# A change to a kernel

A Trainium2 kernel in raw Bass. Each change is traced through the code before it is run; then its result is given, and at the end why.

## The inputs

The reference program's inputs, by name, type and shape:

~~~text
x: float32 [2, 512, 1024]
ctx_4096: float32 [2, 1024, 1024]
fside_BxSxS_0: float32 [2, 512, 512]
L1_xattn_W1: float32 [6, 6]
L1_xattn_g1: float32 [6]
L1_xattn_b1: float32 [6]
L1_xattn_W2: float32 [3, 6]
L1_xattn_g2: float32 [3]
L1_xattn_b2: float32 [3]
L1_xattn_W3: float32 [1, 3]
L1_xattn_g3: float32 [1]
L1_xattn_b3: float32 [1]
~~~

## The kernel

This version passes the check below. Parts that the changes do not touch are left out, as marked.

~~~python
from contextlib import ExitStack
import numpy as np
import concourse.bass as bass
from concourse import mybir
F32 = mybir.dt.float32
F32R = mybir.dt.float32r
BF16 = mybir.dt.bfloat16
U32 = mybir.dt.uint32
ALU = mybir.AluOpType
ACT = mybir.ActivationFunctionType
AX_X = mybir.AxisListType.X
P = 128
# ... lines 13 to 23 left out
def build(nc, x, ctx, fside, W1, g1, b1, W2, g2, b2, W3, g3, b3, out):
    B, C, N = x.shape
# ... lines 26 to 29 left out
    TILES = B * NT
    NH = N // HALF
    AB = N // P
    CH = 4
    CHUNKS = TILES // CH
# ... lines 35 to 38 left out
    U = TILES * K1
# ... lines 40 to 45 left out
    with ExitStack() as st:
        def sb(name, shape, dt):
            return st.enter_context(nc.sbuf_tensor(name, shape, dt))
        def sem(name):
            return st.enter_context(nc.semaphore(name))
# ... lines 51 to 64 left out
        part = sb("part", [P, 1], F32)
# ... lines 66 to 69 left out
        idx = sb("idx", [P, TILES, KP], U32)
        own = sb("own", [P, 3, TILES], F32)
# ... lines 72 to 74 left out
        a_row = sb("a_row", [P, P], BF16)
# ... lines 76 to 80 left out
        a_rows = nc.dram_tensor("a_rows", [CHUNKS, P, P], BF16, kind="Internal").ap()
        att_d = nc.dram_tensor("att_d", [CHUNKS, P, NG * HALF], F32, kind="Internal").ap()
# ... lines 83 to 99 left out
        NB = 7
        KH = K1 // 2
        near = scratch[:, 0:3 * U].rearrange("p (j t k) -> p j t k", j=3, t=TILES)
        oh_r = scratch[:, 1440:1500].bitcast(BF16).rearrange("p (k r) -> p k r", k=KH)
        r_all = scratch[:, 1500:1756].bitcast(BF16).rearrange("p (t k) -> p t k", t=TILES)
# ... lines 105 to 107 left out
        bc = [scratch[:, 2372 + 960 * i:3332 + 960 * i].bitcast(BF16) for i in range(3)]             + [more[:, i, 0:960].bitcast(BF16) for i in range(4)]
        att32 = scratch[:, 2400:2912].rearrange("p (t k) -> p t k", t=TILES)
# ... lines 110 to 158 left out
        s_v = sem("scores_ready")
        s_add = [sem(f"squares_added{i}") for i in range(2)]
        s_top = sem("topk_step")
        s_near = sem("nearest_removed")
        s_sel = sem("selection_done")
        s_adj = sem("adj_ready")
        s_diag = sem("adj_diagonal_ready")
        s_adjT = sem("adj_transposed")
        s_nbr = sem("nbr_ready")
        s_x = [sem(f"x_loaded{i}") for i in range(3)]
        s_p32 = sem("p_ready")
        s_p0 = sem("p_high_ready")
        s_p1 = sem("p_low_ready")
        s_wm = sem("wp_done")
        s_yh = sem("y_high_ready")
        s_yl = sem("y_low_ready")
        s_m = sem("agg_done")
        s_xu = sem("x_updated")
        s_link = sem("dve_link")
        s_af = sem("a_index_ready")
        s_aT = sem("a_index_transposed")
# ... lines 180 to 186 stand in the diff
        s_mlp = sem("mlp_to_act")
        s_act = sem("act_to_mlp")
        s_bnin = sem("bn_partial_ready")
        s_bnps = sem("bn_summed")
        s_att = sem("att_ready")
        s_scT = sem("att_transposed")
        s_sct = sem("att_columns_copied")
        s_h12 = sem("att_high_rounded")
        s_attq = sem("att_parts_ready")
        s_st = [sem(f"spread_stored{i}") for i in range(2)]
        s_back = [sem(f"attention{c}_loaded") for c in range(CHUNKS)]
        s_oa = sem("a_onehot_ready")
        s_eq = sem("r_onehot_ready")
        s_mv = sem("weighted_onehot_ready")
        s_iota = sem("repeated_iotas_ready")
        s_sc = sem("spread_done")
        s_scc = sem("spread_copied")
        s_xT = sem("xT_done")
        s_xTh = sem("xT_high_ready")
        s_xTl = sem("xT_low_ready")
        s_f = sem("attended")
        s_fo = sem("result_ready")
        s_out = sem("out_stored")
        MLP = {e: n + 1 for n, e in enumerate(
            ("sqrt", "atan", "bn1s", "bn1a", "bn2s", "bn2a", "bn3s", "bn3a", "exp"))}
        DONE = {"sqrt": 1, "atan": 2, "bn1s": 3, "bn1a": 9, "bn2s": 10, "bn2a": 13, "bn3s": 14, "bn3a": 15,
                "exp": 16}
        STEPS = 3 * (KP // 8) - 1
        STEP_LIST = [(T, n) for n in range(3, STEPS) for T in (6, 7)] \
            + [(T, n) for Q in range(NT, TILES, 2) for n in range(3) for T in (Q, Q + 1)] \
# ... lines 217 to 229 stand in the diff
        S_END = 2 * (16 * ITS - S0)
        TAIL = 4
        QUARTER = NG // 4
        FREE_AT = [max(1, 2 * (16 * (ITS - 1) - S0 + 1)), S_END + 1, S_END + 4 * TAIL + 2, S_END + 8 * TAIL + 1]
        LOAD_AT = {}
        for c in range(CHUNKS):
            for j in range(4):
                q = max(NG * c + QUARTER * (j + 1) + 1, FREE_AT[c] + 2 * j)
                LOAD_AT.setdefault(min(q, CHUNKS * NG - 1), []).append((c, j))
        block = st.enter_context(nc.Block())
        def tail_groups(i):
# ... lines 241 to 248 stand in the diff
                if b:
                    if k < 2:
                        sp.wait_ge(s_sq, k + 1)
                        sp.wait_ge(s_pl0, k + 1)
                    else:
                        sp.wait_ge(s_add[k % 2], k // 2)
                sp.dma_start(stage[k], ctx[b, k * P:(k + 1) * P, :]).then_inc(s_stage[k], 16)
            for k in range(KT):
                load_stage(0, k)
            for i in (1, 0):
                sp.dma_start(w_raw[i], fside[i].rearrange("(t p) c -> p t c", p=P)).then_inc(s_w[i], 16)
            for k in range(KT):
                load_stage(1, k)
            off = 0
            for w in (W1, g1, b1, W2, g2, b2, W3, g3, b3):
                n = int(np.prod(w.shape))
                flat = w.rearrange("a b -> (a b)") if len(w.shape) == 2 else w
                sp.dma_start(prm[:, off:off + n], flat.unsqueeze(0).to_broadcast([P, n])).then_inc(s_prm, 16)
                off += n
            for b in range(B):
                for j in range(3):
                    sp.dma_start(tab[:, b, j, :], ctx[b, 2 - j, :].rearrange("(a r) -> a r", r=AB)) \
                        .then_inc(s_prm, 16)
                    sp.dma_start(own[:, j, b * NT:(b + 1) * NT],
                                 ctx[b, 2 - j, :].rearrange("(t p) -> p t", p=P),
                                 allow_slow_non_contiguous=True).then_inc(s_prm, 16)
            sp.wait_ge(s_wh, CT)
            sp.wait_ge(s_wl, CT)
            sp.dma_start(w1_keep, w_flat.bitcast(F32)).then_inc(s_wkeep, 16)
            sp.wait_ge(s_add[0], KT // 2 - 1 + KT - 3)
            for hf in range(NH):
                cols = slice(hf * HALF, (hf + 1) * HALF)
                sp.dma_start(X[:, 0, :, cols],
                             x[0].rearrange("(t p) n -> p t n", p=P)[:, :, cols]).then_inc(s_x[hf], 16)
            sp.wait_ge(s_add[0], KT // 2 - 1 + KT - 1)
            sp.wait_ge(s_v, TILES - 1)
            sp.wait_ge(s_p1, 2 * CT)
# ... lines 286 to 301 stand in the diff
                    sp.dma_start(bc[u % NB],
                                 a_rows[c, k:k + KH, :].rearrange("k n -> (k n)").unsqueeze(0)
                                 .to_broadcast([P, KH * P])).then_inc(s_bc[u % NB], 16)
            def load_attention(c, j):
                for i in range(2):
                    sp.wait_ge(s_st[i], 16 * (NG * c + QUARTER * (j + 1)) // 2)
                if c < 2:
                    sp.wait_ge(s_m, 2 * CT * (ITS - 1 + c))
                else:
                    sp.wait_ge(s_f, CT * (c - 1))
                cols = slice(QUARTER * HALF * j, QUARTER * HALF * (j + 1))
                sp.dma_start(att_flat[c % 2][:, cols].bitcast(F32), att_d[c][:, cols]).then_inc(s_back[c], 16)
            for q in range(CHUNKS * NG):
                sp.wait_ge(s_scc, q + 1)
                sp.dma_start(att_d[q // NG, :, (q % NG) * HALF:(q % NG + 1) * HALF],
                             spread_s[q % 2]).then_inc(s_st[q % 2], 16)
                for c, j in LOAD_AT.get(q, []):
                    load_attention(c, j)
            for c in range(CHUNKS):
                b, hf = c // NH, c % NH
                for t in range(CT):
                    sp.wait_ge(s_fo, CT * c + t + 1)
                    sp.dma_start(out[b, t * P:(t + 1) * P, hf * HALF:(hf + 1) * HALF],
                                 X[:, b, t, hf * HALF:(hf + 1) * HALF]).then_inc(s_out, 16)
            sp.wait_ge(s_out, 16 * CHUNKS * CT)
        @block.gpsimd
        def _(pool):
# ... lines 329 to 336 left out
            pool.iota(part[:], pattern=[[0, 1]], base=0, channel_multiplier=1,
                      allow_small_or_imprecise_dtypes=True).then_inc(s_const, 1)
            for t in range(CH):
                pool.wait_ge(s_const, 6 + t)
                pool.memset(slot_t[t * KP:(t + 1) * KP, :], float(t)).then_inc(s_const, 1)
            pool.wait_ge(s_const, 6 + CH)
# ... lines 343 to 371 left out
            add_norm(1)
            add_norm(2)
            diagonal(1)
            add_norm(3)
            diagonal(2)
            for k in range(KT):
                low_part(k, 0)
            add_norm(4)
            diagonal(3)
            for k in range(4):
                low_part(k, 1)
            add_norm(5)
            for k in range(1, 4):
                add_square(KT + k)
            diagonal(4)
            add_norm(6)
            for k in range(4, 6):
                add_square(KT + k)
            diagonal(5)
            add_norm(7)
            for k in range(6, KT):
# ... lines 393 to 398 stand in the diff
                pool.tensor_tensor(p_l[:, t, hf * HALF:(hf + 1) * HALF], p32(n),
                                   p_h[:, t, hf * HALF:(hf + 1) * HALF].bitcast(F32),
                                   ALU.subtract).then_inc(s_p1, 1)
            for n in range(CT):
                p_low(n)
            diagonal(6)
            diagonal(7)
            add_norm(11)
            add_norm(12)
            for n in range(CT, 2 * CT):
                p_low(n)
            for T in range(13, TILES):
                add_norm(T)
            for it in range(ITS):
                for s_ in range(16):
# ... lines 414 to 419 stand in the diff
                                  allow_small_or_imprecise_dtypes=True).then_inc(s_iota, 1)
                        pool.iota(iota_k, pattern=[[1, KP]], base=0, channel_multiplier=0,
                                  allow_small_or_imprecise_dtypes=True).then_inc(s_iota, 1)
                    if s_ >= NT and it + 1 < ITS:
                        p_low(2 * CT * (it + 1) + s_ - NT)
        @block.scalar
        def _(act):
            def w_high(n):
                t = n % CT
                act.wait_ge(s_wps, n + 1)
                if n == CT:
                    act.wait_ge(s_wkeep, 16)
                act.copy(wT[:, 0, t, :], w_bank(n)).then_inc(s_wh, 1)
            def high_part(k):
                act.wait_ge(s_stage[k], 16)
                act.copy(pts_h[:, k, :], stage[k]).then_inc(s_ph, 1)
            def high_half(k, hf):
                cols = slice(hf * HALF, (hf + 1) * HALF)
                if hf == 0:
                    act.wait_ge(s_stage[k], 32)
                    act.wait_ge(s_g, 4)
# ... lines 441 to 456 left out
            def norm_out(b):
                for hf in range(NH):
                    act.wait_ge(s_sqmm, NH * b + hf + 1)
                    act.activation(sq_half[b][:, hf * HALF:(hf + 1) * HALF], bank[4 + hf][:], ACT.Copy,
                                   scale=-0.5 * P).then_inc(s_nsq, 1)
            def gram_out(T):
                if T == NT - 1:
                    act.wait_ge(s_kdone, KT)
                else:
                    act.wait_ge(s_g, T + 1 if T < NT else T)
                if T == NT:
                    act.wait_ge(s_wps, 2 * CT)
                for c0, c1, o in PIECES[T % NT]:
                    own0 = max(c0, T % NT * P)
                    act.copy(score[T][:, own0:c1], bank[2 * (T % 2) + o][:, own0 - c0:c1 - c0]).then_inc(s_gc, 1)
            def mirror_out(T):
                b, t = T // NT, T % NT
                if T == NT:
                    act.wait_ge(s_sel, 1)
                    act.wait_ge(s_add[0], KT // 2 - 1 + 2)
                for i, r in enumerate(MIRROR[t]):
                    act.wait_ge(s_turn, mirrors_done(T) - len(MIRROR[t]) + i + 1)
                    group = bank[4 if r[0] < 4 else 5][:].rearrange("p (u n) -> p u n", n=P)[:, r[0] % 4:r[-1] % 4 + 1]
                    tiles = (scores0[:] if b == 0 else score1[r[0] // 4])[:, (r[0] if b == 0 else r[0] % 4):
                                                                         (r[-1] if b == 0 else r[-1] % 4) + 1,
                                                                         t * P:(t + 1) * P]
                    act.copy(tiles, group).then_inc(s_tc, 1)
            def nbr_out(T):
                act.wait_ge(s_adjT, T + 1)
                if T == NT:
                    act.wait_ge(s_sel, NT)
                act.copy(nbr[T // NT][:, :, (T % NT) * P:(T % NT + 1) * P],
                         bank[6 + T % 2][:].bitcast(BF16).rearrange("p (m n) -> p m n", m=NT)) \
                    .then_inc(s_nbr, 1)
            def adjacency(T):
                act.wait_ge(s_near, T + 1)
                if T >= 2:
                    act.wait_ge(s_adjT, T - 1)
                act.activation(adj[:, T % 2, :], score[T] if T else score0, ACT.Relu, bias=minus_one[:, 0:1],
                               scale=2.0 / REMOVED).then_inc(s_adj, 1)
            high_part(0)
            for n in range(1, KT):
                high_part(n)
                square(n - 1)
            square(KT - 1)
            gram_out(0)
            norm_out(0)
            mirror_out(0)
            adjacency(0)
            gram_out(1)
            for n in range(CT):
                w_high(n)
# ... lines 509 to 516 stand in the diff
            mirror_out(3)
            nbr_out(1)
            for k in range(4, KT):
                high_half(k, 0)
            gram_out(4)
            adjacency(2)
            mirror_out(4)
            gram_out(5)
            for n in range(CT, 2 * CT):
# ... lines 526 to 536 stand in the diff
            gram_out(8)
            nbr_out(3)
            for n in range(KT + 4, 2 * KT):
# ... lines 540 to 556 stand in the diff
                act.wait_ge(s_p32, n + 1)
                act.copy(p_h[:, t, hf * HALF:(hf + 1) * HALF], p32(n)).then_inc(s_p0, 1)
            def y_high(g):
                it, m = g // NT, g % NT
                act.wait_ge(s_wm, g + 1)
                if m == 0 and it:
                    act.wait_ge(s_m, 2 * CT * it)
                act.copy(y_h[:, m, :], bank[g % 3][:]).then_inc(s_yh, 1)
            def a_row_out(c):
                act.wait_ge(s_aT, c + 1)
                if c:
                    act.wait_ge(s_arow, 16 * c)
                act.copy(a_row[:], bank[6][:, 384:HALF]).then_inc(s_ar, 1)
            def bn_sqrt(ev, n):
                act.wait_ge(s_mlp, MLP[ev])
                act.activation(stat[:, 40:40 + n], stat[:, 34:34 + n], ACT.Sqrt).then_inc(s_act, 1)
            def bn_apply(ev, first, n):
                act.wait_ge(s_mlp, MLP[ev])
                for c in range(n):
                    act.activation(slots(first + c), slots(first + c), ACT.Identity, bias=stat[:, 58 + c:59 + c],
                                   scale=stat[:, 52 + c:53 + c]).then_inc(s_act, 1)
            def side(g):
                for T in ADJ_AT.get(g, ()):
# ... lines 580 to 587 stand in the diff
                for m in NET_AT.get(g, ()):
                    if m == 4:
                        act.wait_ge(s_mlp, MLP["sqrt"])
                        act.activation(slots(6, 2), slots(4, 2), ACT.Sqrt).then_inc(s_act, 1)
                    if m == 10:
                        act.wait_ge(s_mlp, MLP["atan"])
                        act.activation(slots(6, 2), slots(8, 2), ACT.Arctan).then_inc(s_act, 1)
                    if m == 25:
                        bn_sqrt("bn1s", 6)
                    if m == 26:
                        bn_apply("bn1a", 0, 6)
                    if m == 38:
                        bn_sqrt("bn2s", 3)
                    if m == 39:
                        bn_apply("bn2a", 6, 3)
                    if m == 45:
                        bn_sqrt("bn3s", 1)
                    if m == 46:
                        bn_apply("bn3a", 0, 1)
                    if m == 47:
                        act.wait_ge(s_mlp, MLP["exp"])
# ... lines 609 to 611 left out
                if T0 + 2 <= g < T0 + 2 + CHUNKS:
                    round_high(g - T0 - 2)
                if g > S0:
                    spread_out(2 * (g - S0) - 1)
                if g >= 16 * ITS - AB:
                    xT_high(g - 16 * ITS + AB)
            def columns():
                act.wait_ge(s_scT, 1)
                act.copy(aT, bank[6][:].unsqueeze(2).to_broadcast([P, HALF, 2])).then_inc(s_sct, 1)
                act.wait_ge(s_scT, 2)
                act.activation(rT, bank[7][:].unsqueeze(2).to_broadcast([P, HALF, 2]), ACT.Identity,
                               bias=slot_t[:, 0:1]).then_inc(s_sct, 1)
            def round_high(c):
                act.wait_ge(s_scT, 3)
                if c:
                    act.wait_ge(s_attq, c)
                act.copy(att_h12[:], bank[6][:, c * P:(c + 1) * P]).then_inc(s_h12, 1)
            def spread_out(q):
                act.wait_ge(s_sc, q + 1)
                if q >= 2:
                    act.wait_ge(s_st[q % 2], 16 * (q // 2))
                act.copy(spread_s[q % 2].rearrange("p (x n) -> p n x", n=GN),
                         bank[6 + q % 2][:].rearrange("p (n x) -> p n x", n=GN)).then_inc(s_scc, 1)
            def xT_high(n):
# ... lines 636 to 649 stand in the diff
            nbr_out(6)
            nbr_out(7)
            for it in range(ITS):
                for m in range(NT):
                    if 16 * it + m > S0:
                        spread_out(2 * (16 * it + m - S0) - 2)
                    y_high(NT * it + m)
                    side(16 * it + m)
                for j in range(2 * CT):
                    if 16 * it + NT + j > S0:
                        spread_out(2 * (16 * it + NT + j - S0) - 2)
                    if it + 1 < ITS:
                        p_high(2 * CT * (it + 1) + j)
                    side(16 * it + NT + j)
            spread_out(S_END - 2)
            spread_out(S_END - 1)
            for i in range(CHUNKS * CT):
                if i < AB and len(tail_groups(i)) <= 2:
                    xT_high(AB + i)
                for n, q in enumerate(tail_groups(i)):
                    if n == 2 and i < AB:
# ... lines 671 to 673 left out
        def _(dve):
# ... lines 675 to 694 left out
            def select_step(T, n):
# ... lines 696 to 716 left out
                elif n == STEPS - 1:
                    ins.then_inc(s_sel, 1)
# ... lines 719 to 722 left out
            def select(tiles, first=0, end=STEPS):
                for n in range(first, end):
                    for T in tiles:
                        select_step(T, n)
            dve.wait_ge(s_const, 7 + CH)
            for k in range(KT):
                pts_low(k)
                if k >= 3 and k % 2:
                    dve.wait_ge(s_sq, k + 1)
                    if k > 3:
                        dve.wait_ge(s_add[1], k // 2 - 1)
                    dve.tensor_tensor(acc[1], acc[1], stage[k], ALU.add).then_inc(s_add[1], 1)
            for hf in range(NH):
                cols = slice(hf * HALF, (hf + 1) * HALF)
                dve.wait_ge(s_gc, 2)
                dve.wait_ge(s_nsq, hf + 1)
                link(dve.tensor_tensor(score0[:, cols], score[0][:, cols], sq_half[0][:, cols], ALU.add))
            select([0])
            for n in range(CT):
                w_low(n)
            select([1])
            select([2], 0, 6)
            for n in range(CT, 2 * CT):
                w_low(n)
            select([2], 6)
            select([3], 0, 3)
            for k in range(4, KT):
# ... lines 750 to 756 stand in the diff
            link(dve.tensor_copy(tab_p[:, 1], tab_rest[:]))
            link(dve.tensor_tensor(tab_rest[:], tab_rest[:], tab_p[:, 1], ALU.subtract))
            dve.tensor_copy(tab_p[:, 2], tab_rest[:]).then_inc(s_tab, 1)
            def p_make(n):
                it = n // (2 * CT)
                b, hf, t = it % B, (n % (2 * CT)) // CT, n % CT
                if it < B:
                    dve.wait_ge(s_x[hf if it == 0 else 2], 16)
                else:
                    dve.wait_ge(s_xu, 2 * CT * (it - 1))
                if n == 0:
                    dve.wait_ge(s_add[0], KT // 2 - 1 + KT - 1)
                if n == CT + 2:
                    dve.wait_ge(s_sqmm, 2 * NH)
                if it and n % (2 * CT) == 0:
                    dve.wait_ge(s_wm, NT * it)
                if n >= 2 * CT:
                    dve.wait_ge(s_p1, n - 1)
                src = X[:, b, t, hf * HALF:(hf + 1) * HALF]
                dve.scalar_tensor_tensor(p32(n), src, SLOPE0, src, ALU.mult, ALU.max).then_inc(s_p32, 1)
            def y_low(g):
                m = g % NT
                dve.wait_ge(s_yh, g + 1)
                dve.tensor_tensor(y_l[:, m, :], bank[g % 3][:], y_h[:, m, :].bitcast(F32),
                                  ALU.subtract).then_inc(s_yl, 1)
            def x_update(g):
                it, j = g // (2 * CT), g % (2 * CT)
                b, hf, t = it % B, j // CT, j % CT
                dst = X[:, b, t, hf * HALF:(hf + 1) * HALF]
                dve.wait_ge(s_m, g + 1)
                dve.scalar_tensor_tensor(dst, bank[3 + g % 3][:], 1.0 / (K0 + 1.0), dst,
                                         ALU.mult, ALU.add).then_inc(s_xu, 1)
            def index_rows(c):
                src = idx[:, CH * c:CH * (c + 1), :].rearrange("p t k -> p (t k)")
                if c:
                    dve.wait_ge(s_aT, c)
                link(dve.tensor_scalar(i_u, src, 3, None, ALU.logical_shift_right))
                link(dve.tensor_copy(a_f, i_u))
                link(dve.tensor_scalar(i_u, src, AB - 1, None, ALU.bitwise_and))
                dve.tensor_copy(r_all[:, CH * c:CH * (c + 1), :].rearrange("p t k -> p (t k)"), i_u) \
# ... lines 797 to 804 stand in the diff
                link(dve.tensor_tensor(oh_r, r_all[:, T, k0:k0 + KH].unsqueeze(2).to_broadcast([P, KH, AB]),
                                       iota_r[:, 0:AB].unsqueeze(1).to_broadcast([P, KH, AB]), ALU.is_equal))
                dve.wait_ge(s_look, u + 1)
                dve.tensor_tensor(pick, bank[6 + u % 2][:, 0:3 * KH * AB]
                                  .rearrange("p (k j r) -> p k j r", k=KH, j=3),
                                  oh_r.unsqueeze(2).to_broadcast([P, KH, 3, AB]), ALU.mult).then_inc(s_pick, 1)
                dve.wait_ge(s_pick, u + 1)
                link(dve.tensor_reduce(near[:, :, T, k0:k0 + KH], pick.rearrange("p k j r -> p j k r"),
                                       AX_X, ALU.add))
            def tt(o, a, b_, op):
                link(dve.tensor_tensor(o, a, b_, op))
            def ts(o, a, s1, op0, s2=None, op1=None):
                if op1 is None:
                    link(dve.tensor_scalar(o, a, s1, None, op0))
                else:
                    link(dve.tensor_scalar(o, a, s1, s2, op0, op1))
            def stt(o, a, s_, b_, op0, op1):
                link(dve.scalar_tensor_tensor(o, a, s_, b_, op0, op1))
            def mix(first, src, ws, fresh=True):
                for j, a in enumerate(src):
# ... lines 825 to 863 left out
            own_k = own[:].unsqueeze(3).to_broadcast([P, 3, TILES, K1])
            def grid(a):
                return slots(a).rearrange("p (t k) -> p t k", t=TILES)
            def network(n):
# ... lines 868 to 962 left out
                if n == 47:
                    leaky(0, 1, "bn3a")
                    link(dve.tensor_reduce(small[:, 0:TILES], grid(0), AX_X, ALU.max))
                    dve.tensor_tensor(grid(0), grid(0), small[:, 0:TILES].unsqueeze(2)
                                      .to_broadcast([P, TILES, K1]), ALU.subtract).then_inc(s_mlp, 1)
                if n == 48:
                    dve.wait_ge(s_act, DONE["exp"])
                    link(dve.tensor_reduce(small[:, 16:16 + TILES], grid(1), AX_X, ALU.add))
                    link(dve.reciprocal(small[:, 32:32 + TILES], small[:, 16:16 + TILES]))
                    link(dve.memset(att32[:, :, K1:KP], 0.0))
                    tt(att32[:, :, 0:K1], grid(1), small[:, 32:32 + TILES].unsqueeze(2)
                       .to_broadcast([P, TILES, K1]), ALU.mult)
            def index_columns():
# ... lines 976 to 979 left out
                dve.tensor_scalar(r4_all, i_all, float(CH), None, ALU.mult).then_inc(s_att, 1)
# ... lines 981 to 992 left out
            def onehots(q):
                n0 = (q // NG) * P + (q % NG) * GN
                if q == 0:
                    dve.wait_ge(s_sct, 2)
                    dve.wait_ge(s_iota, 2)
                    dve.wait_ge(s_attq, CHUNKS)
                if q >= 2:
                    dve.wait_ge(s_sc, q - 1)
                def against(out, col, row, m):
                    return dve.tensor_tensor(
                        out.rearrange("p n (x y) -> p n x y", y=2),
                        col[:, n0:n0 + GN].unsqueeze(2).to_broadcast([P, GN, m // 2, 2]),
                        row.rearrange("p (x y) -> p x y", y=2).unsqueeze(1).to_broadcast([P, GN, m // 2, 2]),
                        ALU.is_equal)
                against(eq[q % 2], rT, iota_k, KP).then_inc(s_eq, 1)
                against(oa[q % 2], aT, iota_a, P).then_inc(s_oa, 1)
                dve.wait_ge(s_eq, q + 1)
                dve.tensor_tensor(mv[q % 2].rearrange("p n i (x y) -> p n i x y", y=2),
                                  eq[q % 2].rearrange("p n (x y) -> p n x y", y=2).unsqueeze(2)
                                  .to_broadcast([P, GN, 4, KP // 2, 2]),
                                  att_q[:, n0:n0 + GN].unsqueeze(3).to_broadcast([P, GN, 4, KP // 2, 2]),
                                  ALU.mult).then_inc(s_mv, 1)
            def xT_low(n):
                dve.wait_ge(s_xTh, n + 1)
                dve.tensor_tensor(xT[n // AB][:, 1, n % AB, :], bank[n % 2][:],
                                  xT[n // AB][:, 0, n % AB, :].bitcast(F32), ALU.subtract).then_inc(s_xTl, 1)
# ... lines 1019 to 1029 stand in the diff
                for m in NET_AT.get(g, ()):
                    network(m)
                if g == T0 - 1:
                    index_columns()
                if T0 + 3 <= g < T0 + 3 + CHUNKS:
                    att_parts(g - T0 - 3)
                if g >= S0:
                    onehots(2 * (g - S0))
                if g > 16 * ITS - AB:
# ... lines 1039 to 1045 stand in the diff
                for m in range(NT):
                    side(16 * it + m)
                    y_low(NT * it + m)
                    if 16 * it + m >= S0:
                        onehots(2 * (16 * it + m - S0) + 1)
                for j in range(2 * CT):
                    side(16 * it + NT + j)
                    x_update(2 * CT * it + j)
                    if it + 1 < ITS:
                        p_make(2 * CT * (it + 1) + j)
                    if 16 * it + NT + j >= S0:
                        onehots(2 * (16 * it + NT + j - S0) + 1)
            def result(i):
                c, t = i // CT, i % CT
                b, hf = c // NH, c % NH
                dve.wait_ge(s_f, i + 1)
                dst = X[:, b, t, hf * HALF:(hf + 1) * HALF].rearrange("p (t q n) -> p q t n", t=CH, n=GN)
                dve.tensor_tensor(dst, bank[4 + t % 2][:].rearrange("p (q t n) -> p q t n", q=NG, t=CH),
                                  dst, ALU.add).then_inc(s_fo, 1)
            xT_low(AB - 1)
            for i in range(CHUNKS * CT):
# ... lines 1067 to 1076 left out
            result(CHUNKS * CT - 1)
        @block.tensor
        def _(pe):
# ... lines 1080 to 1141 left out
            def gram(T):
                if T >= 2:
                    pe.wait_ge(s_gc, pieces_done(T - 2))
                if T == NT:
                    pe.wait_ge(s_wl, 2 * CT)
                if T == 0:
                    for k in range(KT):
                        for c0, c1, o in PIECES[0]:
                            ready(T, k, c0)
                            mm = product(T, k, c0, c1, o)
                else:
                    for i, (c0, c1, o) in enumerate(PIECES[T % NT]):
                        for k in range(KT):
                            if T == NT:
                                ready(T, k, c0)
                            mm = product(T, k, c0, c1, o)
                            if T == NT - 1:
                                mm.then_inc(s_kdone, 1)
                            if i == 0 and k == 4 and T != NT:
                                turn_blocks(T - 1)
                if T != NT - 1:
                    mm.then_inc(s_g, 1)
            def adj_turn(T):
                pe.wait_ge(s_diag, T + 1)
                if T in (0, 2):
                    pe.wait_ge(s_wl, CT if T == 0 else 2 * CT)
                if T >= 2:
                    pe.wait_ge(s_nbr, T - 1)
                for m in range(NT):
                    mm = pe.transpose(bank[6 + T % 2][:].bitcast(BF16)[:, m * P:(m + 1) * P],
                                      adj[:, T % 2, m * P:(m + 1) * P], ident_b[:])
                mm.then_inc(s_adjT, 1)
            pe.wait_ge(s_const, 7 + CH)
            gram(0)
            norms(0)
# ... lines 1177 to 1184 stand in the diff
            gram(5)
            for n in range(CT, 2 * CT):
                w_turn(n)
            gram(6)
            gram(7)
            adj_turn(2)
            gram(8)
            adj_turn(3)
            gram(9)
            gram(10)
            adj_turn(4)
            gram(11)
            adj_turn(5)
            gram(12)
            norms(1)
            gram(13)
            gram(14)
            gram(15)
            def wp(g):
                it, m = g // NT, g % NT
                if m in (0, NT // 2):
# ... lines 1206 to 1219 left out
            def aggregate(g):
                it, j = g // (2 * CT), g % (2 * CT)
                b, hf, t = it % B, j // CT, j % CT
                if it < B and j == 0:
                    pe.wait_ge(s_nbr, NT * (it + 1))
                if g >= 3:
                    pe.wait_ge(s_xu, g - 2)
                elif g:
                    pe.wait_ge(s_tc, mirrors_done(TILES - 1))
                else:
                    pe.wait_ge(s_gc, pieces_done(TILES - 1))
                for m in range(NT):
                    if j == 0:
                        pe.wait_ge(s_yl, NT * it + m + 1)
                    for part_, y in enumerate((y_h, y_l)):
                        mm = pe.matmul(bank[3 + g % 3][:], y[:, m, t * P:(t + 1) * P],
                                       nbr[b][:, m, hf * HALF:(hf + 1) * HALF],
                                       start=(m == 0 and part_ == 0), stop=(m == NT - 1 and part_ == 1))
                mm.then_inc(s_m, 1)
            def turn_a(c):
                pe.wait_ge(s_af, c + 1)
                if c:
# ... lines 1242 to 1258 stand in the diff
                        mm = pe.matmul(bank[6 + u % 2][:, k * 3 * AB:(k + 1) * 3 * AB],
                                       bc[u % NB][:, k * P:(k + 1) * P],
                                       tab_p[:, i, b].rearrange("p j r -> p (j r)"),
                                       start=(i == 0), stop=(i == 2))
                mm.then_inc(s_look, 1)
            def bn_sum(layer, n):
                pe.wait_ge(s_bnin, layer)
                pe.matmul(bank[7][:, 480:480 + 2 * n], mean_mat[:], stat[:, 0:2 * n],
                          start=True, stop=True).then_inc(s_bnps, 1)
            def side(g):
                if g == 1:
                    adj_turn(6)
# ... lines 1271 to 1278 stand in the diff
                for m in NET_AT.get(g, ()):
                    if m == 24:
                        bn_sum(1, 6)
                    if m == 37:
                        bn_sum(2, 3)
                    if m == 44:
                        bn_sum(3, 1)
                if g == T0 + 1:
                    turn_att()
                if g > S0:
                    spread(2 * (g - S0) - 1)
                if g >= 16 * ITS - AB:
                    turn_x(g - 16 * ITS + AB)
            def turn_att():
                pe.wait_ge(s_att, 1)
                for c in range(CHUNKS):
                    mm = pe.transpose(bank[6][:, c * P:(c + 1) * P], a_all[:, c * P:(c + 1) * P], ident[:])
                mm.then_inc(s_scT, 1)
                for c in range(CHUNKS):
                    mm = pe.transpose(bank[7][:, c * P:(c + 1) * P], r4_all[:, c * P:(c + 1) * P], ident[:])
                mm.then_inc(s_scT, 1)
                pe.wait_ge(s_sct, 1)
                for c in range(CHUNKS):
                    mm = pe.transpose(bank[6][:, c * P:(c + 1) * P],
                                      att32[:, CH * c:CH * (c + 1), :].rearrange("p t k -> p (t k)"), ident[:])
                mm.then_inc(s_scT, 1)
            def spread(q):
                pe.wait_ge(s_oa, q + 1)
                pe.wait_ge(s_mv, q + 1)
                if q == 0:
                    pe.wait_ge(s_attq, CHUNKS)
# ... lines 1310 to 1365 left out
            for i in range(CHUNKS * CT):
# ... lines 1367 to 1383 left out
~~~

## The check

Each version is built for the chip and then run in the instruction-level simulator with its race detector on. The run must end, and the outputs must be finite and agree with the reference within bounds. A version can fail by a data race, a semaphore race, a deadlock, NaN or inf, wrong values, a read of memory that it has not written, or a refusal by the build. The simulator fills memory that was never written with NaN and refuses most reads of bytes that still belong to an earlier tile. The race detector takes semaphore waits and drains, with what follows from them, as order. Queue order serves between TensorE's matmuls and transposes, except in the row-tile case below; on another engine it does not order a compute instruction's write after an earlier compute instruction's read, whatever the distance. It also counts as data races, when nothing orders them, two engines on one PSUM bank and 32-partition quadrant, reads included; two matmuls from different row tiles of one tiling mode into one bank and quadrant; and two Pool instructions in which different Q7 cores both read or both write the same 16 partitions, the cores being counted from each operand's start partition. A wait on an engine's compute instruction covers its earlier compute instructions. Most reads of SBUF or PSUM bytes last written under another tensor's name are refused, padding included.

## Change 1, to the kernel above

~~~diff
--- before.py
+++ after.py
@@ -180,7 +180,7 @@
         s_ar = sem("a_row_ready")
         s_arow = sem("a_rows_stored")
         s_bc = [sem(f"a_broadcast{i}") for i in range(NB)]
-        s_oh = sem("onehot_ready")
+        s_oh = [sem("even_onehot_ready"), sem("odd_onehot_ready")]
         s_look = sem("lookup_done")
         s_pick = sem("lookup_read")
         s_tab = sem("table_ready")
@@ -217,13 +217,14 @@
             + [(T, n) for Q in range(NT, TILES, 2) for n in range(3, STEPS) for T in (Q, Q + 1)]
         SEL_AT = {g: STEP_LIST[2 * g:2 * g + 2] for g in range(len(STEP_LIST) // 2)}
         ADJ_AT = {g: (NT + 2 * i, NT + 2 * i + 1) for i, g in enumerate((11, 14, 17, 20))}
-        R0 = 47
+        ROWS_AT = {36: 0, 39: 1, 42: 2, 52: 3}
+        TURN_AT = {g + 1: c for g, c in ROWS_AT.items()}
         G0 = 52
         M0 = G0 + TILES + 2
-        NET = [(0,), (1,), (2,), (3, 4), ((5, 0),), ((5, 1), (5, 2)), (6,), (7,), (8, (9, 0)), ((9, 1),),
-               ((9, 2), 10), (11,), (12, 13), (14, 15), (16,), (17, 18), (19,), (20, 21), (22,), (24,), (25,), (26,),
-               (27, 28), (29,), (30, 31), (32,), (33, 34), (35,), (37,), (38,), (39,), (40,), (41, 42), (44,), (45,),
-               (46,), (47,), (48,)]
+        NET = [(0,), (1,), (2,), (3, 4), ((5, 0),), ((5, 1),), ((5, 2),), (6,), (7,), (8,), ((9, 0),), ((9, 1),),
+               ((9, 2), 10), (11,), (12, 13), (14,), (15,), (16,), (17,), (18,), (19,), (20,), (21,), (22,), (),
+               (24, 25), (26,), (27, 28), (29, 30), (31, 32), (33, 34), (35,), (), (37, 38), (39,), (40,), (41, 42),
+               (), (44, 45), (46,), (47,), (48,)]
         NET_AT = {M0 + i: items for i, items in enumerate(NET)}
         T0 = M0 + len(NET) + 1
         S0 = T0 + 6
@@ -241,8 +242,6 @@
             return range(min(S_END + TAIL * i, CHUNKS * NG), min(S_END + TAIL * (i + 1), CHUNKS * NG))
         def w_bank(n):
             return bank[(6, 7, 4, 5, 0, 2, 6, 7)[n]][:]
-        def row_turned(g):
-            return min(max((g - R0 - 2) // 4 + 1, 0), CHUNKS)
         @block.sync
         def _(sp):
             def load_stage(b, k):
@@ -286,16 +285,22 @@
             sp.dma_start(X[:, 1], x[1].rearrange("(t p) n -> p t n", p=P)).then_inc(s_x[2], 16)
             sp.wait_ge(s_adjT, TILES)
             sp.wait_ge(s_sel, NT + 4)
-            sp.wait_ge(s_adjT, TILES)
-            sp.wait_ge(s_sel, TILES)
             for c in range(CHUNKS):
-                sp.wait_ge(s_ar, c + 1)
-                sp.dma_start(a_rows[c], a_row[:]).then_inc(s_arow, 16)
-                sp.wait_ge(s_arow, 16 * (c + 1))
+                if c < CHUNKS - 1:
+                    sp.wait_ge(s_ar, c + 1)
+                    sp.dma_start(a_rows[c], a_row[:]).then_inc(s_arow, 16)
+            for c in range(CHUNKS):
                 for t in range(2 * CH):
                     u = 2 * CH * c + t
+                    if u == 0:
+                        sp.wait_ge(s_arow, 16 * (CHUNKS - 1))
                     if u == 3:
                         sp.wait_ge(s_sel, TILES)
+                    if u == 9:
+                        sp.wait_ge(s_ar, CHUNKS)
+                        sp.dma_start(a_rows[CHUNKS - 1], a_row[:]).then_inc(s_arow, 16)
+                    if u == 2 * CH * (CHUNKS - 1):
+                        sp.wait_ge(s_arow, 16 * CHUNKS)
                     if u >= NB:
                         sp.wait_ge(s_look, u - NB + 1)
                     k = (t // 2) * KP + (t % 2) * KH
@@ -393,6 +398,9 @@
                 add_square(KT + k)
             for T in range(NT, 11):
                 add_norm(T)
+            def onehot_a(u):
+                pool.wait_ge(s_bc[u % NB], 16 * (u // NB + 1))
+                pool.tensor_scalar(bc[u % NB], bc[u % NB], part[:, 0:1], None, ALU.is_equal).then_inc(s_oh[1], 1)
             def p_low(n):
                 hf, t = (n % (2 * CT)) // CT, n % CT
                 pool.wait_ge(s_p0, n + 1)
@@ -414,6 +422,8 @@
                     g = 16 * it + s_
                     for T in ADJ_AT.get(g, ()):
                         diagonal(T)
+                    if G0 <= g < G0 + TILES:
+                        onehot_a(2 * (g - G0) + 1)
                     if g == T0:
                         pool.wait_ge(s_att, 1)
                         pool.iota(iota_a, pattern=[[1, P]], base=0, channel_multiplier=0,
@@ -509,8 +519,8 @@
             mirror_out(1)
             gram_out(2)
             nbr_out(0)
+            adjacency(1)
             mirror_out(2)
-            adjacency(1)
             gram_out(3)
             for k in range(4):
                 high_half(k, 0)
@@ -526,11 +536,11 @@
                 w_high(n)
             mirror_out(5)
             gram_out(6)
-            nbr_out(2)
             for k in range(KT):
                 high_half(k, 1)
             mirror_out(6)
             gram_out(7)
+            nbr_out(2)
             adjacency(3)
             for n in range(KT, KT + 4):
                 square(n)
@@ -540,17 +550,17 @@
                 square(n)
             mirror_out(8)
             gram_out(9)
+            mirror_out(9)
             adjacency(4)
-            mirror_out(9)
+            adjacency(5)
+            gram_out(10)
+            mirror_out(10)
             nbr_out(4)
-            gram_out(10)
-            adjacency(5)
-            mirror_out(10)
             gram_out(11)
             mirror_out(11)
-            norm_out(1)
             nbr_out(5)
             gram_out(12)
+            norm_out(1)
             mirror_out(12)
             def p_high(n):
                 hf, t = (n % (2 * CT)) // CT, n % CT
@@ -580,8 +590,8 @@
                     adjacency(T)
                 for T in ADJ_AT.get(g - 2, ()):
                     nbr_out(T)
-                if (g - R0) % 4 == 2 and 0 <= (g - R0) // 4 < CHUNKS:
-                    a_row_out((g - R0) // 4)
+                if g in TURN_AT:
+                    a_row_out(TURN_AT[g])
                 if g == 16 + NT:
                     act.wait_ge(s_wm, 2 * NT)
                     act.dma_start(w_flat.bitcast(F32), w1_keep).then_inc(s_wback, 16)
@@ -636,14 +646,14 @@
                 act.wait_ge(s_xT, n + 1)
                 act.copy(xT[n // AB][:, 0, n % AB, :], bank[n % 2][:]).then_inc(s_xTh, 1)
             act.wait_ge(s_g, NT + 3)
+            gram_out(13)
+            mirror_out(13)
+            gram_out(14)
             for j in range(CT):
                 p_high(j)
-            gram_out(13)
+            mirror_out(14)
             adjacency(6)
-            mirror_out(13)
-            gram_out(14)
             adjacency(7)
-            mirror_out(14)
             gram_out(15)
             for j in range(CT, 2 * CT):
                 p_high(j)
@@ -750,7 +760,6 @@
                 low_half(k)
             select([3], 3)
             select([4, 5])
-            select([6, 7], 0, 2)
             dve.wait_ge(s_prm, 16 * (9 + 6 * B))
             link(dve.tensor_copy(tab_p[:, 0], tab[:]))
             link(dve.tensor_tensor(tab_rest[:], tab[:], tab_p[:, 0], ALU.subtract))
@@ -797,8 +806,7 @@
                     .then_inc(s_af, 1)
             def onehot_a(u):
                 dve.wait_ge(s_bc[u % NB], 16 * (u // NB + 1))
-                dve.tensor_scalar(bc[u % NB], bc[u % NB], part[:, 0:1], None, ALU.is_equal) \
-                    .then_inc(s_oh, 1)
+                dve.tensor_scalar(bc[u % NB], bc[u % NB], part[:, 0:1], None, ALU.is_equal).then_inc(s_oh[0], 1)
             def pick_r(u):
                 T, k0 = u // 2, (u % 2) * KH
                 dve.wait_ge(s_af, T // CH + 1)
@@ -1019,11 +1027,10 @@
             def side(g):
                 for T, n in SEL_AT.get(g, ()):
                     select_step(T, n)
-                if (g - R0) % 4 == 0 and 0 <= (g - R0) // 4 < CHUNKS:
-                    index_rows((g - R0) // 4)
-                for u in (2 * (g - G0), 2 * (g - G0) + 1):
-                    if 0 <= u < 2 * TILES:
-                        onehot_a(u)
+                if g in ROWS_AT:
+                    index_rows(ROWS_AT[g])
+                if G0 <= g < G0 + TILES:
+                    onehot_a(2 * (g - G0))
                 for u in (2 * (g - G0) - 4, 2 * (g - G0) - 3):
                     if 0 <= u < 2 * TILES:
                         pick_r(u)
@@ -1039,7 +1046,7 @@
                     xT_low(g - 16 * ITS + AB - 1)
             for n in range(CT):
                 p_make(n)
-            select([6, 7], 2, 3)
+            select([6, 7], 0, 3)
             for n in range(CT, 2 * CT):
                 p_make(n)
             for it in range(ITS):
@@ -1177,8 +1184,8 @@
             gram(1)
             for n in range(CT):
                 w_turn(n)
+            gram(2)
             adj_turn(0)
-            gram(2)
             gram(3)
             gram(4)
             adj_turn(1)
@@ -1242,17 +1249,14 @@
                     pe.wait_ge(s_ar, c)
                 else:
                     pe.wait_ge(s_nbr, TILES)
-                u = min(2 * (R0 + 4 * c - G0), 2 * TILES - 2)
-                if u >= 0:
-                    pe.wait_ge(s_pick, u + 1)
                 pe.transpose(bank[6][:, 384:HALF], a_f, ident[:]).then_inc(s_aT, 1)
             def lookup(u):
-                pe.wait_ge(s_oh, u + 1)
+                pe.wait_ge(s_oh[u % 2], u // 2 + 1)
                 if u == 0:
                     pe.wait_ge(s_tab, 1)
                 if u >= 2:
                     pe.wait_ge(s_pick, u - 1)
-                pe.wait_ge(s_ar, row_turned(G0 + 1 + u // 2))
+                pe.wait_ge(s_ar, CHUNKS)
                 b = u // (2 * NT)
                 for k in range(KH):
                     for i in range(3):
@@ -1271,8 +1275,8 @@
                     adj_turn(7)
                 for T in ADJ_AT.get(g - 1, ()):
                     adj_turn(T)
-                if (g - R0) % 4 == 2 and 0 <= (g - R0) // 4 < CHUNKS:
-                    turn_a((g - R0) // 4)
+                if g in TURN_AT:
+                    turn_a(TURN_AT[g])
                 for u in (2 * (g - G0) - 2, 2 * (g - G0) - 1):
                     if 0 <= u < 2 * TILES:
                         lookup(u)
~~~

### Trace

1. Hunks in order.
 - `s_oh` becomes two semaphores, even and odd.
 - `ROWS_AT` and `TURN_AT` replace `R0`; `NET` is respread, which moves `T0` and `S0`. `row_turned` goes.
 - SP: stores of `a_rows` 0..2 come first, store 3 moves to u == 9, and `s_arow` waits stand at u == 0 and u == 24.
 - Pool: new `onehot_a` on odd u, in place on `bc`.
 - ACT: `adjacency`, `mirror_out`, `nbr_out`, `norm_out` and `p_high` are reordered; `a_row_out` follows `TURN_AT`.
 - DVE: the first two select steps of tiles 6, 7 move behind `p_make`; `onehot_a` keeps even u; `index_rows` goes to g = 36, 39, 42, 52.
 - PE: `gram(2)` before `adj_turn(0)`; `turn_a` loses its `s_pick` wait; `lookup` waits on `s_oh[u % 2]` and `s_ar` at `CHUNKS`.

2. Constants. `near` takes 3*U = 1440 columns, so U = 480, TILES = 16 and K1 = 30. `KH*AB*2` bytes fits `oh_r` (60 words = 120 bf16 = 15*8). Each of the four chunks of CH = 4 fills 128 partitions with KP = 32; KP = 32 gives STEPS = 11.

3. Even and odd counts. `lookup(u)` waits `s_oh[u % 2] >= u//2+1`. DVE makes u = 0, 2, ..., 30 and Pool 1, 3, ..., 31, each at g = 52..67. For u = 0 it needs one even, for u = 31 sixteen odd. Each semaphore has one producer. Closed.

4. Is the Pool operation legal? Its operands are SBUF `bc` and `part[:, 0:1]`, fp32 and per partition, and each core stays on its own partitions. `part` was written by Pool and increments `s_const`; `pool.wait_ge(s_const, 6 + CH)` follows it. `bc` is reloaded only after `sp.wait_ge(s_look, u - NB + 1)`, and that lookup waited for the one-hot. Closed.

5. `a_row` traffic. ACT `a_row_out(c)` waits `s_arow >= 16*c`; SP issues store c after `s_ar >= c+1`. Store 1 therefore starts only after store 0 has landed, so 16, 32 and 48 have one meaning each. Store 3 at u == 9 follows `s_ar` 4; loads from chunk 3 start at u = 24 behind `s_arow` 64. Closed.

6. Deadlock around g = 53? PE runs `turn_a(3)` and then `lookup(0)` with `s_ar` 4. ACT `side(53)` makes `a_row_out(3)`, needing `s_aT` 4 and `s_arow` 48. SP has store 2 out by then. DVE gave `s_af` 4 at g = 52. The load for u = 0 needs only `s_arow` 48. SP at u = 7 needs `s_look` 1, which it gets, and at u = 9 `s_look` 3, from `lookup(2)` behind `pick_r(0)` at g = 54. No cycle.

7. PSUM bank 6. `turn_a` at g = 37, 40, 43, 53 writes columns 384..511. `turn_a(0)` waits `s_nbr` 16. Each later one waits `s_ar` c, so ACT's read has ended. The removed `s_pick` wait guarded DVE reads of lookups, and none precedes `lookup(0)`, which stands after `turn_a(3)`. `lookup` waits `s_ar` 4. Closed.

8. ACT and PE reorders. `nbr_out(0)` needs `adj_turn(0)`, now after `gram(2)`; `gram(2)` needs only `s_gc` for tile 0. `adjacency(1)` before `mirror_out(2)` needs `s_near` 2, from work already issued. `adjacency(5)` needs `s_adjT` 4, after `gram(8)`. `norm_out(1)` after `gram_out(12)` matches PE's `gram(12)`, `norms(1)`. `p_high(0..3)` after `gram_out(14)` needs `s_p32`; PE's `gram(13)` and `gram(14)` show no wait on Pool's `p_low`. No cycle in the printed lines.

9. When are the `idx` rows finished? STEP_LIST has 16 steps (tiles 6, 7), then 24 (n = 0..2 of tiles 8..15), then 64, two per g: g = 0..7, 8..19, 20..51. Tiles 8, 9 end at 27, tiles 10, 11 at 35, 12, 13 at 43, and 14, 15 at 51. `index_rows(2)` at 42 reads tiles 8..11. The `link` waits of `index_rows(0)` at 36 and `index_rows(1)` at 39 stand between, and a wait on a DVE instruction covers earlier ones. Closed.

10. `index_rows(3)` at g = 52 reads `idx[:, 12:16]`. Steps (14, 10) and (15, 10) are issued in `side(51)`. With STEPS = 3*4-1 the last step is the fourth index search, which writes `idx` and ends with `ins.then_inc(s_sel, 1)`. Does DVE wait for it before the read? What follows on DVE:
 - rest of `side(51)`: 51 is not in `ROWS_AT`, and `onehot_a`, `pick_r` and `NET_AT` (from M0 = 70) start later;
 - `y_low(27)`: `dve.wait_ge(s_yh, 28)`, met by ACT after `wp(27)`, whose `p` inputs were made by g = 47;
 - `side(52)`: no `SEL_AT` entry, then `index_rows(3)` with `dve.wait_ge(s_aT, 3)`, met by `turn_a(2)` at g = 43;
 - `link(dve.tensor_scalar(i_u, src, 3, ...))` reads `idx` at once.
 None of these waits reaches the g = 51 steps. No `s_sel` wait stands in `index_rows`. The Trainium skill's VectorE page says the drain between two DVE operations does not make a same-engine read after write safe.

11. Was this covered before? Formerly `index_rows(3)` ran at 47+12 = 59, behind many `link` waits in `pick_r` from g = 54. The move to 52 removes them. The body of `select_step` is partly left out. A wait after its last step would cover this, but the printed end is a plain `then_inc(s_sel, 1)`, and tiles are interleaved in pairs so that waits come at the next step of the same tile.

12. A second place of that kind: `index_rows(0)` at g = 36 writes `i_u` one g after tiles 10, 11 were last searched at 35. SP's `s_sel >= NT + 4` before loading `bc` suggests that scratch shares bytes with score tiles. The placement of `i_u` is left out, so this is only possible.

13. `NET`: 38 entries become 42, so `T0` = 113 and `S0` = 119. `(24, 25)` in one g: `bn_sum` waits `s_bnin` and `bn_sqrt` waits `s_mlp`; producers come earlier or in the same g without a visible cycle. The network body is left out.

14. Weighing: no deadlock or counting fault shows. The strongest fault is step 10, the DVE read of `idx` for tiles 14, 15 with no semaphore between it and the write, met at g = 52 on every schedule; step 12 would be the same class. The forecast is a data race, with the hidden end of `select_step` as the remaining doubt.

Verdict before the run: it fails with a data race (chance of passing: 24 in 100).

### Result

The version failed with a data race.

~~~text
RaceCondition: Single-core race (core 0)
READ(idx) without proper synchronization with prior op WRITE(idx) which is DVE instruction #300, but this READ is only synchronized with DVE instructions through #298.
Prior Instruction I-2209 : DVE MaxIndex wait:S[topk_step]>=143 out=[dt.uint32@idx_set+472:[[512, 128], [1, 8]]] in=[dt.float32@vals_set+24:[[64, 128], [1, 8]], dt.float32@more_set+2048:[[4096, 128], [1, 1024]]]  update:S[selection_done]++1
Current Instruction I-2215 : DVE TensorScalarPtr wait:S[a_index_transposed]>=3 out=[dt.uint32@scratch_set+1756:[[6304, 128], [1, 128]]] in=[dt.uint32@idx_set+384:[[512, 128], [1, 128]], 3] op0=AluOpType.logical_shift_right reverse0=False op1=AluOpType.bypass reverse1=False apply_transpose=False is_tensor_scalar_addr=False is_scalar_tensor_tensor=False is_tensor_tensor_scan=False negate_second_output=False  update:S[dve_link]++1
~~~

## Trying a fix

Step 10 found it: prior I-2209 (DVE #300) writes idx+472 = 14*32+24, the last eight of tile 14, raising selection_done; current I-2215, `index_rows(3)`, reads 384..511 behind a_index_transposed >= 3, synchronized only through #298. The repair waits for the chunk's finished tiles on `s_sel`.

~~~diff
--- before.py
+++ after.py
@@ -797,4 +797,5 @@
                                          ALU.mult, ALU.add).then_inc(s_xu, 1)
             def index_rows(c):
+                dve.wait_ge(s_sel, CH * (c + 1))
                 src = idx[:, CH * c:CH * (c + 1), :].rearrange("p t k -> p (t k)")
                 if c:
~~~

`s_sel` rises once per tile in tile order, so counts 4, 8, 12 and 16 cover each chunk; 16 includes tiles 14 and 15 from g = 51. Every counted increment stands earlier on DVE, so no deadlock arises, and later increments follow the counted ones through the search waits. The remaining risk is a second fault after g = 52, in the Pool one-hots, the bank 6 traffic or the respread `NET`, whose body is left out. Chance of passing: 80 in 100.

The patched version passed the check.

The run confirms that the wait orders the read and that no second fault shows in the check; the patched version was not run on a chip. The patch cures the fault, and DVE now may not start `index_rows(3)` before the last selections finish. For c below 3 the counted selections were ordered already, as far as the `link` waits of step 9 and the search waits show, whose bodies are left out. The forecast's order "through the search waits" rests on the left-out body of `select_step`.

## Why change 1 failed

The check takes only waits and drains as order between DVE accesses. Before the change `index_rows(3)` ran at g = 59, after `onehot_a` had waited on loads behind `sp.wait_ge(s_sel, TILES)`. For a chip, the Trainium skill's VectorE page denies that the drain suffices, yet it measured that one intervening DVE operation removes staleness, and `y_low(27)` lies between. Harm there is unsettled.

The trace in hindsight. The trace's forecast was right, by the real cause. Step 10 decided it, and the result settles step 11's doubt: no hidden wait follows the last step.

Step 4's "fp32" holds for `part` alone, since `bc` is bitcast to BF16. Step 8 goes beyond the printed code where it says "`gram(2)` needs only `s_gc` for tile 0": `gram(2)` also calls `turn_blocks(1)`, whose body is left out and may hold further waits. Step 11 omits SP's `s_sel` wait, which reached DVE through `s_bc`.

Step 12 left open where `i_u` lies; the message puts it at `scratch_set+1756`. At g = 36 the patched version adds only a wait for `s_sel` 4 and passes, so that doubt did not show in the check. Step 13 rests on a network body left out.

To carry over. When a consumer of DVE results is moved earlier on the same DVE queue, list the waits and drains between the last write and the read, including indirect ones through other engines, and check that one reaches that write.
